# A change to a kernel

A Trainium2 kernel in raw Bass. Each change is traced through the code before it is run; then its result is given, and at the end why.

## The inputs

The reference program's inputs, by name, type and shape:

~~~text
x: float32 [128, 32, 256]
ctx_1024: float32 [128, 257, 256]
mask_1x1xSxS2_bk0: bool [1, 1, 32, 257]
L0_xattn_Wq: float32 [256, 256]
L0_xattn_bq: float32 [256]
L0_xattn_Wk: float32 [256, 256]
L0_xattn_bk: float32 [256]
L0_xattn_Wv: float32 [256, 256]
L0_xattn_bv: float32 [256]
L0_xattn_Wo: float32 [256, 256]
L0_xattn_bo: float32 [256]
L0_attn_W_in: float32 [256, 1024]
L0_attn_b_in: float32 [1024]
L0_attn_conv_w: float32 [512, 1, 4]
L0_attn_conv_b: float32 [512]
L0_attn_A: float32 [512, 16]
L0_attn_C: float32 [512, 16]
L0_attn_Dp: float32 [512]
L0_attn_W_out: float32 [512, 256]
L0_attn_b_out: float32 [256]
L0_ffn_gate_w: float32 [16, 256]
L0_ffn_e_bias: float32 [16]
L0_ffn_gate_proj: float32 [16, 128, 256]
L0_ffn_up_proj: float32 [16, 128, 256]
L0_ffn_down_proj: float32 [16, 256, 128]
L0_ffn_shared_gate_w: float32 [128, 256]
L0_ffn_shared_up_w: float32 [128, 256]
L0_ffn_shared_down_w: float32 [256, 128]
~~~

## The kernel

This version passes the check below. Parts that the changes do not touch are left out, as marked.

~~~python
import concourse.bass as bass
from concourse import mybir
from concourse.alu_op_type import AluOpType as ALU
from contextlib import ExitStack
F32 = mybir.dt.float32
F32R = mybir.dt.float32r
ACT = mybir.ActivationFunctionType
AX = mybir.AxisListType.X
P = 128
BATCH, SEQ, DM = 128, 32, 256
KEYS = 257
HEADS, DK = 16, 16
TOK = BATCH * SEQ
NT = TOK // P
CH = DM // P
BLK = 512
NB = TOK // BLK
TPB = BLK // P
BPB = BLK // SEQ
EI = 512
ECH = EI // P
NS = 16
TAPS = 4
# ... lines 24 to 27 left out
NEG = -3.0e38
SCALE = 0.25
PAIRS = BATCH // 2
PK = 2 * KEYS
WIN = 258
def wait(eng, sem, count):
    if isinstance(count, int) and count <= 0:
        return
    eng.wait_ge(sem, count)
class Chain:
    def __init__(self, eng, sem):
        self.eng, self.sem, self.base, self.n = eng, sem, 0, 0
    def at(self, base):
        self.base, self.n = base, 0
    def add(self, ins):
        self.n += 1
        ins.then_inc(self.sem, 1)
    def sync(self):
        wait(self.eng, self.sem, self.base + self.n)
# ... lines 47 to 51 left out
def split_matmul(nc, out, lhs, rhs, start, stop, **kw):
    nc.tensor.matmul(out, lhs[0], rhs[0], start=start, stop=False, **kw)
    nc.tensor.matmul(out, lhs[1], rhs[0], start=False, stop=False, **kw)
    return nc.tensor.matmul(out, lhs[0], rhs[1], start=False, stop=stop, **kw)
class Mem:
    def __init__(self, nc, ctx, tag):
        self.nc, self.ctx, self.tag = nc, ctx, tag
    def sb(self, name, shape, dt=F32):
        return self.ctx.enter_context(self.nc.sbuf_tensor(f"{self.tag}_{name}", shape, dt))
    def ps(self, name, shape=(P, 512)):
        return self.ctx.enter_context(self.nc.psum_tensor(f"{self.tag}_{name}", list(shape), F32))
    def sem(self, name):
        return self.ctx.enter_context(self.nc.semaphore(f"{self.tag}_{name}"))
def inverse_deviation(nc, tag, mv, rstd):
    with ExitStack() as ctx:
        m = Mem(nc, ctx, tag)
        ve, sd = m.sb("ve", [P, NT]), m.sb("sd", [P, NT])
        var_ready, sqrt_ready, rstd_ready = m.sem("var_ready"), m.sem("sqrt_ready"), m.sem("rstd_ready")
        block = ctx.enter_context(nc.Block())
        @block.vector
        def _(dve):
            nc.vector.tensor_scalar(ve[:, :], mv[:, :, 1], EPS, None, ALU.add).then_inc(var_ready, 1)
            dve.wait_ge(sqrt_ready, 1)
            nc.vector.reciprocal(rstd[:, :], sd[:, :]).then_inc(rstd_ready, 1)
            dve.wait_ge(rstd_ready, 1)
        @block.scalar
        def _(act):
            act.wait_ge(var_ready, 1)
            nc.scalar.activation(sd[:, :], ve[:, :], ACT.Sqrt).then_inc(sqrt_ready, 1)
def normalise_and_transpose(nc, tag, x_tok, mv, rstd, ident, xTh, xTl):
    with ExitStack() as ctx:
# ... lines 83 to 85 left out
        xn_ready, tp_ready = m.sem("xn_ready"), m.sem("tp_ready")
        hi_ready, lo_ready = m.sem("hi_ready"), m.sem("lo_ready")
        block = ctx.enter_context(nc.Block())
# ... lines 89 to 96 left out
        def low_part(dve, n, par):
            dve.wait_ge(hi_ready, n + 1)
            cols = bass.ds(n * BLK, BLK)
# ... lines 100 to 102 left out
        def _(dve):
            normalise(dve, 0, 0)
            normalise(dve, 1, 1)
            low_part(dve, 0, 0)
            with dve.Fori(0, NB // 2 - 1) as k:
                normalise(dve, k * 2 + 2, 0)
                low_part(dve, k * 2 + 1, 1)
                normalise(dve, k * 2 + 3, 1)
                low_part(dve, k * 2 + 2, 0)
            low_part(dve, NB - 1, 1)
            dve.wait_ge(lo_ready, NB)
# ... lines 114 to 123 left out
        def _(pe):
            transposes(pe, 0, 0)
            transposes(pe, 1, 1)
            with pe.Fori(0, NB // 2 - 1) as k:
                transposes(pe, k * 2 + 2, 0)
                transposes(pe, k * 2 + 3, 1)
        @block.scalar
        def _(act):
            with act.Fori(0, NB // 2) as k:
                for par in range(2):
                    n = k * 2 + par
                    act.wait_ge(tp_ready, n + 1)
                    nc.scalar.activation(xTh[:, :, bass.ds(n * BLK, BLK)], tp[par][:, :, :],
                                         ACT.Copy).then_inc(hi_ready, 1)
def set_up(nc, a, c):
    with ExitStack() as ctx:
# ... lines 140 to 145 left out
        x_in, w_in, b_in = m.sem("x_in"), m.sem("w_in"), m.sem("b_in")
        made, chain, aggr = m.sem("made"), m.sem("chain"), m.sem("aggr")
        block = ctx.enter_context(nc.Block())
        @block.sync
        def _(sp):
            sp.dma_start(c["x_tok"][:, :, :], a["x"].rearrange("(t p) d -> p t d", p=P)).then_inc(x_in, 16)
            for i, w in enumerate(("Wq", "Wk", "Wv")):
                sp.dma_start(w_raw[:, i, :, :], a[w].rearrange("(c p) n -> p c n", p=P)).then_inc(w_in, 16)
            sp.dma_start(c["w_o"][:, :, :], a["Wo"].rearrange("(c p) n -> p c n", p=P)).then_inc(b_in, 16)
        @block.scalar
        def _(act):
            act.dma_start(mask_i[:, :], a["mask"]).then_inc(b_in, 16)
            act.dma_start(c["b_qk"][:, :, :], a["b_qk"]).then_inc(b_in, 16)
            act.dma_start(c["b_v"][:, :], a["b_v"]).then_inc(b_in, 16)
            act.dma_start(c["b_o"][:, :], a["b_o"]).then_inc(b_in, 16)
        @block.gpsimd
        def _(pool):
            ch = Chain(pool, made)
            ch.add(pool.memset(c["ident"][:, :], 0.0))
            ch.add(pool.memset(c["head_rows"][:, :], 1.0))
            ch.sync()
            ch.link(pool.affine_select(out=c["ident"][:, :], in_=c["ident"][:, :], compare_op=ALU.not_equal,
                                       fill=1.0, base=0, pattern=[[-1, P]], channel_multiplier=1))
            ch.link(pool.affine_select(out=c["head_rows"][:, :], in_=c["head_rows"][:, :], compare_op=ALU.is_ge,
                                       fill=0.0, base=0, pattern=[[-DK, 8]], channel_multiplier=1))
            ch.link(pool.affine_select(out=c["head_rows"][:, :], in_=c["head_rows"][:, :], compare_op=ALU.is_ge,
                                       fill=0.0, base=DK - 1, pattern=[[DK, 8]], channel_multiplier=-1))
        @block.vector
        def _(dve):
# ... lines 175 to 182 left out
            dve.wait_ge(aggr, NT)
# ... lines 184 to 199 left out
            dve.wait_ge(aggr, 2 * NT)
def queries(nc, a, c, xTh, xTl):
    with ExitStack() as ctx:
# ... lines 203 to 208 left out
        S = {k: m.sem(k) for k in ("last_in", "rows_zero", "last_hi_ready", "last_lo_ready", "v_ready", "rows_ready",
                                   "rows_out")}
        q_ready, qh_ready, ql_ready, biased = m.sem("q_ready"), m.sem("qh_ready"), m.sem("ql_ready"), m.sem("biased")
        block = ctx.enter_context(nc.Block())
        @block.tensor
        def _(pe):
# ... lines 215 to 219 left out
            def block_of_queries(n):
                cols = bass.ds(n * BLK, BLK)
# ... lines 222 to 233 left out
        def _(act):
            with act.Fori(0, NB) as n:
                for o in range(CH):
                    act.wait_ge(q_ready, n * CH + o + 1)
                    nc.scalar.activation(c["qTh"][:, o, bass.ds(n * BLK, BLK)], qp[o][:, :], ACT.Identity,
                                         bias=c["b_qk"][:, 0, o:o + 1]).then_inc(qh_ready, 1)
        @block.sync
        def _(sp):
            sp.dma_start(last_raw[:, :, :], a["ctx_lastT"]).then_inc(S["last_in"], 16)
            sp.wait_ge(S["rows_ready"], 4)
            sp.dma_start(a["v_last"], v_rows[:, :, :]).then_inc(S["rows_out"], 16)
            sp.wait_ge(S["rows_out"], 16)
        @block.vector
        def _(dve):
# ... lines 248 to 254 left out
            for g in range(4):
                cols = slice(g * 64, (g + 1) * 64)
                nc.vector.tensor_tensor(v_rows[:, g, cols], vp[:, cols], c["b_v"][:, cols], ALU.add
                                        ).then_inc(S["rows_ready"], 1)
            with dve.Fori(0, NB) as n:
                for o in range(CH):
                    dve.wait_ge(qh_ready, n * CH + o + 1)
                    cols = bass.ds(n * BLK, BLK)
                    nc.vector.scalar_tensor_tensor(
                        out=c["qTl"][:, o, cols], in0=qp[o][:, :], scalar=c["b_qk"][:, 0, o:o + 1],
                        in1=c["qTh"][:, o, cols].bitcast(F32), op0=ALU.add, op1=ALU.subtract).then_inc(ql_ready, 1)
            dve.wait_ge(ql_ready, NB * CH)
        @block.gpsimd
        def _(pool):
            pool.memset(v_rows[:, :, :], 0.0).then_inc(S["rows_zero"], 1)
            pool.tensor_tensor(c["x_tok"][:, :, :], c["x_tok"][:, :, :],
                               c["b_o"][:, :].unsqueeze(1).to_broadcast([P, NT, DM]), ALU.add).then_inc(biased, 1)
            pool.wait_ge(biased, 1)
def attention(nc, a, c):
    with ExitStack() as ctx:
# ... lines 275 to 293 left out
        proj = [m.ps(f"proj{i}") for i in range(3)]
# ... lines 295 to 300 left out
        S = {k: m.sem(k) for k in (
# ... lines 302 to 307 left out
        block = ctx.enter_context(nc.Block())
        def load(sp, n, par):
            if not isinstance(n, int):
                n = sp.snap(n)
            wait(sp, S["proj_ready"], (n - 1) * NU)
# ... lines 313 to 323 left out
        def _(sp):
            load(sp, 0, 0)
            load(sp, 1, 1)
            sp.wait_ge(S["v_last_zero"], 2)
            load_last(sp, 0, 0)
            load_last(sp, 1, 1)
            with sp.Fori(1, PAIRS // 2) as k:
                load(sp, k * 2, 0)
                load_last(sp, k * 2, 0)
                load(sp, k * 2 + 1, 1)
                load_last(sp, k * 2 + 1, 1)
        def arrived(eng, n, par):
            eng.wait_ge(S[f"ctx_in{par}"], (n // 2 + 1 if isinstance(n, int) else turn[0] + 3 - par) * 16)
# ... lines 337 to 339 left out
        def pe_k(pe, n, par):
            pe.wait_ge(S["ctx_hi_ready"], n + 1)
            pe.wait_ge(S["ctx_lo_ready"], n + 1)
            for o in range(CH):
                for w, (lo, cols) in enumerate(((0, WIN), (WIN, PK - WIN))):
                    u = o * 2 + w
                    proj_free(pe, n, par, u)
                    bank = proj[u % 3]
# ... lines 348 to 352 left out
                    last.then_inc(S["proj_ready"], 1)
# ... lines 354 to 363 left out
        def pe_v(pe, n, par):
            for b in range(2):
                u = 4 + b
                proj_free(pe, n, par, u)
                bank = proj[u % 3]
# ... lines 369 to 374 left out
                last.then_inc(S["proj_ready"], 1)
        def pe_scores(pe, n, par, first, end):
            for i in range(first, end):
# ... lines 378 to 390 left out
                ci, q0 = g // 2, (g % 2) * P
# ... lines 392 to 431 left out
        def pe_out(pe, t):
            pe.wait_ge(S["oT_ready"], t * 4 + 4)
            wait(pe, S["x_ready"], t)
            for ci in range(CH):
                last = nc.tensor.matmul(yb, oT[:, ci, :], c["w_o"][:, ci, :], start=ci == 0, stop=ci == CH - 1)
            last.then_inc(S["y_ready"], 1)
# ... lines 438 to 455 left out
        def _(pe):
            pe_step(pe, 0, 0)
            pe_step(pe, 1, 1)
            with pe.Fori(0, PAIRS // 2 - 1) as k:
                turn[0] = k
                pe_step(pe, k * 2 + 2, 0)
                pe_step(pe, k * 2 + 3, 1, k)
            pe_transposes(pe, PAIRS - 1, 0)
            pe_transposes(pe, PAIRS - 1, 1)
            pe_last_transpose(pe, PAIRS - 1, True)
            for b in range(2):
                for g in range(2):
                    pe_av(pe, PAIRS - 1, 1, b, g)
            pe_out(pe, NT - 1)
        def act_k(act, n, par, u):
            act.wait_ge(S["proj_ready"], n * NU + u + 1)
# ... lines 472 to 474 left out
            lo, cols = ((0, WIN), (WIN, PK - WIN))[w]
            nc.scalar.activation(k_hi[:, o, lo:lo + cols], proj[u % 3][:, 0:cols], ACT.Identity,
                                 bias=c["b_qk"][:, 1, o:o + 1]).then_inc(S["k_hi_ready"], 1)
        def act_ctx(act, n, par):
            arrived(act, n, par)
            wait(act, S["proj_ready"], (n - 1) * NU)
            nc.scalar.activation(ctx_hi[par][:, :, :], ctx_raw[par][:, :, :], ACT.Copy
                                 ).then_inc(S["ctx_hi_ready"], 1)
        def act_pT(act, p, b):
            act.wait_ge(S["t_ready"], p * 4 + b * 2 + 1)
            wait(act, S["av_ready"], p * 2 + b - 1)
            nc.scalar.activation(pT[b][:, 0, :], tp[0][:, :], ACT.Copy).then_inc(S["pT0_ready"], 1)
        def act_exp(act, n, b):
            wait(act, S["inv_ready"], n * 2 + b - 1)
            for g in range(4):
                act.wait_ge(S["masked"], n * 8 + b * 4 + g + 1)
                nc.scalar.activation(prob[:, b, g, :], prob[:, b, g, :], ACT.Exp, bias=least[b][:, g:g + 1],
                                     scale=-1.0, accum_out=total[b][:, g:g + 1]).then_inc(S["exp_ready"], 1)
# ... lines 493 to 520 left out
        def _(act):
            act_ctx(act, 0, 0)
            act_step(act, 0, 0)
            act_step(act, 1, 1)
            with act.Fori(0, PAIRS // 2 - 2) as k:
                turn[0] = k
                act_step(act, k * 2 + 2, 0)
                act_step(act, k * 2 + 3, 1)
            act_step(act, PAIRS - 2, 0)
            act_step(act, PAIRS - 1, 1, False)
            act_norm(act, PAIRS - 1, 0, (1, 2, 3))
            act_norm(act, PAIRS - 1, 1, (0, 1, 2, 3))
            act_pT(act, PAIRS - 1, 0)
            act_pT(act, PAIRS - 1, 1)
# ... lines 535 to 552 left out
        def _(pool):
            for i in range(2):
                pool.memset(v_last[i][:, :, :], 0.0).then_inc(S["v_last_zero"], 1)
            pool_ctx(pool, 0, 0)
            pool_q(pool, 0, 0)
            pool_q(pool, 0, 1)
            pool_ctx(pool, 1, 1)
            pool_step(pool, 1, 1)
            with pool.Fori(0, PAIRS // 2 - 2) as k:
                turn[0] = k
                pool_step(pool, k * 2 + 2, 0)
                pool_step(pool, k * 2 + 3, 1)
            pool_step(pool, PAIRS - 2, 0)
            pool_step(pool, PAIRS - 1, 1, False)
        def dve_k(dve, n, par, u):
            dve.wait_ge(S["k_hi_ready"], n * 4 + u + 1)
            o, w = u // 2, u % 2
            lo, cols = ((0, WIN), (WIN, PK - WIN))[w]
# ... lines 571 to 578 left out
        def dve_v(dve, n, par, b):
            dve.wait_ge(S["proj_ready"], n * NU + 5 + b)
# ... lines 581 to 588 left out
        def dve_mask_max(dve, n, units):
            for i in units:
# ... lines 591 to 598 left out
                nc.vector.tensor_tensor_reduce(
                    out=prob[:, b, g, :], in0=sc[i % 3][:, off:off + KEYS], in1=c["mask_add"][:, :],
                    scale=-SCALE, scalar=-NEG, op0=ALU.add, op1=ALU.min, accum_out=least[b][:, g:g + 1]
# ... lines 602 to 610 left out
        def dve_o(dve, ch, p, ppar, b):
            ch.sync()
            o = o_ps[b].rearrange("p (g e q) -> p g e q", g=CH, e=2)
            if b == 0 and ppar == 0:
                wait(dve, S["y_ready"], so_far(p, ppar) - 1)
# ... lines 616 to 619 left out
        def dve_x(dve, ch, t, part):
            if t is None:
                return
            if part == 0:
                dve.wait_ge(S["y_ready"], t + 1)
                xt = c["x_tok"][:, bass.ds(t, 1), :].rearrange("p a d -> p (a d)")
                nc.vector.tensor_tensor(xt, yb, xt, ALU.add).then_inc(S["x_ready"], 1)
            elif part == 1:
                dve.wait_ge(S["x_ready"], t + 1)
# ... lines 629 to 671 left out
        def _(dve):
# ... lines 673 to 676 left out
            with dve.Fori(0, PAIRS // 2 - 2) as k:
# ... lines 678 to 685 left out
            dve_step(dve, ch, PAIRS - 1, 1, NT - 2)
# ... lines 687 to 692 left out
                dve_o(dve, ch, PAIRS - 1, 1, b)
            for part in range(4):
                dve_x(dve, ch, NT - 1, part)
            ch.sync()
HALF = 2
HB = NB // HALF
HTOK = TOK // HALF
HBATCH = BATCH // HALF
def recurrent_inputs(nc, a, c):
    with ExitStack() as ctx:
        m = Mem(nc, ctx, "rin")
        raw = m.sb("raw", [P, CH, 2 * EI])
        w_in, rest_in, split = m.sem("w_in"), m.sem("rest_in"), m.sem("split")
        block = ctx.enter_context(nc.Block())
        @block.sync
# ... lines 708 to 718 stand in the diff
            nc.vector.tensor_copy(c["wih"][:, :, :], raw[:, :, :]).then_inc(split, 1)
            dve.wait_ge(split, 1)
# ... lines 721 to 870 stand in the diff
                        ins = nc.vector.scalar_tensor_tensor(
# ... lines 872 to 884 stand in the diff
                    dve.wait_ge(S["op_ready"], ti + 1)
                    xt = c["x_tok"][:, bass.ds(ti, 1), :].rearrange("p a d -> p (a d)")
                    nc.vector.tensor_tensor(xt, op[t % 2][:, 0:DM], xt, ALU.add).then_inc(S["x_ready"], 1)
                    dve.wait_ge(S["x_ready"], ti + 1)
                    settle(nc, spot[0:1, (t % 2) * 2:(t % 2) * 2 + 1])
                    nc.vector.bn_stats(stats[:, :], xt).then_inc(S["stat_step"], 1)
                    dve.wait_ge(S["stat_step"], ti * 3 + 1)
                    settle(nc, spot[0:1, (t % 2) * 2 + 1:(t % 2) * 2 + 2])
                    nc.vector.bn_aggr(mv_tile[:, :], stats[:, :]).then_inc(S["stat_step"], 1)
# ... lines 894 to 918 stand in the diff
        m = Mem(nc, ctx, "rt")
        gw_raw = m.sb("gw_raw", [P, CH, P])
        gwh, gwl = m.sb("gwh", [P, CH, P], F32R), m.sb("gwl", [P, CH, P], F32R)
        e_bias = m.sb("e_bias", [P, NE])
        logT = m.sb("logT", [NE, TOK])
        score, choice = m.sb("score", [P, NT, NE]), m.sb("choice", [P, NT, NE])
        beats = m.sb("beats", [P, NT, NE])
        rank, grank = m.sb("rank", [P, NT, NE]), m.sb("grank", [P, NT, NG])
        pair = [m.sb(f"pair{i}", [P, NT, NG]) for i in range(8)]
        norm = [m.sb(f"norm{i}", [P, NT]) for i in range(2)]
        weight = c["weight"][:, :, 1:]
        lg = [m.ps(f"lg{i}") for i in range(2)]
        tk = m.ps("tk")
        S = {k: m.sem(k) for k in ("gw_in", "bias_in", "zeroed", "gw_ready", "lg_ready", "logT_ready", "tk_ready",
                                   "score_ready", "chain")}
        block = ctx.enter_context(nc.Block())
        @block.sync
        def _(sp):
            sp.wait_ge(S["zeroed"], 1)
            sp.dma_start(gw_raw[:, :, 0:NE], a["gate_wT"].rearrange("(c p) n -> p c n", p=P)).then_inc(S["gw_in"], 16)
            sp.dma_start(e_bias[:, :], a["e_bias"]).then_inc(S["bias_in"], 16)
        @block.gpsimd
        def _(pool):
            pool.memset(gw_raw[:, :, :], 0.0).then_inc(S["zeroed"], 1)
            for i in range(NG):
                last = pool.memset(grank[:, :, i:i + 1], float(NG - 1 - i))
            for i in range(NE):
                last = pool.memset(rank[:, :, i:i + 1], float(NE - 1 - i))
            last.then_inc(S["zeroed"], 1)
            pool.memset(c["weight"][:, :, 0:1], 1.0).then_inc(S["zeroed"], 1)
            pool.wait_ge(S["zeroed"], 3)
        @block.tensor
        def _(pe):
            pe.wait_ge(S["gw_ready"], 2)
            for n in range(NB):
                wait(pe, S["logT_ready"], n - 1)
                for ci in range(CH):
                    cols = slice(n * BLK, (n + 1) * BLK)
                    last = split_matmul(nc, lg[n % 2][:, :], (gwh[:, ci, :], gwl[:, ci, :]),
                                        (xTh[:, ci, cols], xTl[:, ci, cols]), ci == 0, ci == CH - 1)
                last.then_inc(S["lg_ready"], 1)
            pe.wait_ge(S["logT_ready"], NB)
            for t in range(NT):
# ... lines 962 to 965 left out
        def _(act):
            for n in range(NB):
                act.wait_ge(S["lg_ready"], n + 1)
                nc.scalar.activation(logT[:, n * BLK:(n + 1) * BLK], lg[n % 2][0:NE, :], ACT.Copy
                                     ).then_inc(S["logT_ready"], 1)
            act.wait_ge(S["tk_ready"], 1)
            nc.scalar.activation(score[:, :, :].rearrange("p t e -> p (t e)"), tk[:, :], ACT.Sigmoid
                                 ).then_inc(S["score_ready"], 1)
        @block.vector
        def _(dve):
# ... lines 976 to 1017 left out
def experts(nc, a, c, xTh, xTl, out):
    with ExitStack() as ctx:
# ... lines 1020 to 1029 left out
        up = [m.ps(f"up{i}") for i in range(2)]
        yp = m.ps("yp", (P, TPB, DM))
        S = {k: m.sem(k) for k in ("w_in0", "w_in1", "w_hi_ready", "w_lo_ready", "g_ready", "u_ready",
# ... lines 1033 to 1035 left out
        block = ctx.enter_context(nc.Block())
# ... lines 1037 to 1052 left out
        def _(sp):
            def load(e, par):
                if not isinstance(e, int):
                    e = sp.snap(e)
                wait(sp, S["w_lo_ready"], e - 1)
# ... lines 1058 to 1065 left out
            for b in range(NB):
                sp.wait_ge(S["x_ready"], of(NE, b) + 1)
                sp.dma_start(out[b * BLK:(b + 1) * BLK, :].rearrange("(t p) d -> p t d", p=P),
                             c["x_tok"][:, b * TPB:(b + 1) * TPB, :]).then_inc(S["stored"], 16)
            sp.wait_ge(S["stored"], NB * 16)
        @block.tensor
        def _(pe):
            def up_products(e, b, par, bpar):
                i = of(e, b)
                wait(pe, S["act_ready"], i - 1)
                wait(pe, S["h_ready"], i - 1)
                cols = bass.ds(b * BLK, BLK)
# ... lines 1078 to 1083 left out
            def down_product(i, par, bpar):
                pe.wait_ge(S["h_hi_ready"], i + 1)
                pe.wait_ge(S["h_lo_ready"], i + 1)
                wait(pe, S["x_ready"], i)
                for t in range(TPB):
                    hs = slice(t * P, (t + 1) * P)
                    last = split_matmul(nc, yp[:, t, :], (h_hi[bpar][:, hs], h_lo[bpar][:, hs]),
                                        (w_hi[par][:, WG:WG + WD], w_lo[par][:, WG:WG + WD]), True, True)
                last.then_inc(S["y_ready"], 1)
# ... lines 1093 to 1102 left out
        def _(act):
            def split(e, par):
                act.wait_ge(S["w_in%d" % par], pair_of(e) * 16)
                wait(act, S["y_ready"], (e - 1) * NB)
                nc.scalar.activation(w_hi[par][:, :], w_raw[par][:, :], ACT.Copy).then_inc(S["w_hi_ready"], 1)
            def block_of(i, bpar):
                act.wait_ge(S["g_ready"], i + 1)
                wait(act, S["h_ready"], i)
                nc.scalar.activation(act_g[:, :], gp[bpar][:, :], ACT.Silu).then_inc(S["act_ready"], 1)
                act.wait_ge(S["h_ready"], i + 1)
                wait(act, S["y_ready"], i - 1)
                nc.scalar.activation(h_hi[bpar][:, :], h[bpar][:, :], ACT.Copy).then_inc(S["h_hi_ready"], 1)
            def pair_of(e):
                return e // 2 + 1 if isinstance(e, int) else half[0] + 1
            half = [0]
# ... lines 1118 to 1135 left out
        def _(pool):
            def low(i, bpar):
                pool.wait_ge(S["h_hi_ready"], i + 1)
                nc.gpsimd.tensor_tensor(h_lo[bpar][:, :], h[bpar][:, :], h_hi[bpar][:, :].bitcast(F32), ALU.subtract
                                        ).then_inc(S["h_lo_ready"], 1)
            with pool.Fori(0, N * NB // 2) as k:
                low(k * 2, 0)
                low(k * 2 + 1, 1)
        @block.vector
        def _(dve):
            def prepare(e, par):
                wait(dve, S["y_ready"], (e - 1) * NB)
# ... lines 1148 to 1150 left out
            def hidden(i, bpar):
                dve.wait_ge(S["act_ready"], i + 1)
                dve.wait_ge(S["u_ready"], i + 1)
                wait(dve, S["h_lo_ready"], i - 1)
                nc.vector.tensor_tensor(h[bpar][:, :], act_g[:, :], up[bpar][:, :], ALU.mult).then_inc(S["h_ready"], 1)
            def add(e, i, b):
                dve.wait_ge(S["y_ready"], i + 1)
                for t in range(TPB):
                    ti = b * TPB + t
                    xt = c["x_tok"][:, bass.ds(ti, 1), :].rearrange("p a d -> p (a d)")
                    last = nc.vector.scalar_tensor_tensor(
                        out=xt, in0=yp[:, t, :], scalar=c["weight"][:, bass.ds(ti, 1), bass.ds(e, 1)].rearrange("p a b -> p (a b)"),
                        in1=xt, op0=ALU.mult, op1=ALU.add)
                last.then_inc(S["x_ready"], 1)
            def expert(e, par, more=True):
                i0 = of(e, 0)
                hidden(i0, 0)
                if not (isinstance(e, int) and e == 0):
                    add(e - 1, i0 - 1, NB - 1)
# ... lines 1170 to 1173 left out
                with dve.Fori(1, NB // 2) as k:
# ... lines 1175 to 1180 left out
            with dve.Fori(0, NE // 2 - 1) as k:
# ... lines 1182 to 1185 left out
            add(NE, N * NB - 1, NB - 1)
def build(nc, a, out):
    with ExitStack() as ctx:
        m = Mem(nc, ctx, "g")
        c = {"x_tok": m.sb("x_tok", [P, NT, DM]), "mv": m.sb("mv", [P, NT, 2]), "rstd": m.sb("rstd", [P, NT]),
             "ident": m.sb("ident", [P, P])}
        with ExitStack() as actx:
            ma = Mem(nc, actx, "c")
            for name, shape, dt in (
                    ("head_rows", [P, 8], F32), ("odd_even", [P, 2], F32),
                    ("mask_add", [P, KEYS], F32), ("b_qk", [P, 2, CH], F32),
                    ("b_v", [P, DM], F32), ("b_o", [P, DM], F32), ("w_o", [P, CH, DM], F32),
                    ("wh", [P, 3, CH, DM], F32R), ("wl", [P, 3, CH, DM], F32R),
                    ("qTh", [P, CH, TOK], F32R), ("qTl", [P, CH, TOK], F32R)):
                c[name] = ma.sb(name, shape, dt)
            set_up(nc, a, c)
            inverse_deviation(nc, "n1", c["mv"], c["rstd"])
            with ExitStack() as tctx:
                mt = Mem(nc, tctx, "xt1")
                xTh, xTl = mt.sb("xTh", [P, CH, TOK], F32R), mt.sb("xTl", [P, CH, TOK], F32R)
                normalise_and_transpose(nc, "nt1", c["x_tok"], c["mv"], c["rstd"], c["ident"], xTh, xTl)
                queries(nc, a, c, xTh, xTl)
            attention(nc, a, c)
        inverse_deviation(nc, "n2", c["mv"], c["rstd"])
# ... lines 1210 to 1223 stand in the diff
            xTh, xTl = me.sb("xTh", [P, CH, TOK], F32R), me.sb("xTl", [P, CH, TOK], F32R)
            c["weight"] = me.sb("weight", [P, NT, NE + 1])
            normalise_and_transpose(nc, "nt3", c["x_tok"], c["mv"], c["rstd"], c["ident"], xTh, xTl)
            routing(nc, a, c, xTh, xTl)
            experts(nc, a, c, xTh, xTl, out)
def kernel(**inputs):
    import numpy as np
    import concourse.bacc as bacc
    from concourse.bass_utils import run_bass_kernel_spmd as run
    def f(name):
        return np.asarray(inputs[name])
    def padded_bytes(v):
        return np.pad(v.view(np.uint8)[..., None], ((0, 0), (0, 0), (0, 3))).view(np.int32)[..., 0]
    def per_row(v, n):
        return v.reshape(n, P).T
    arrays = {
        "x": f("x").reshape(TOK, DM),
        "ctxT": f("ctx_1024").reshape(BATCH * KEYS, CH, P).transpose(2, 1, 0),
        "ctx_lastT": f("ctx_1024")[:, KEYS - 1].reshape(BATCH, CH, P).transpose(2, 1, 0),
        "mask": padded_bytes(np.tile(f("mask_1x1xSxS2_bk0")[0, 0], (4, 1))),
        "Wq": f("L0_xattn_Wq"), "Wk": f("L0_xattn_Wk"), "Wv": f("L0_xattn_Wv"), "Wo": f("L0_xattn_Wo"),
        "b_qk": np.stack([per_row(f("L0_xattn_bq"), CH), per_row(f("L0_xattn_bk"), CH)], axis=1),
        "b_v": np.broadcast_to(f("L0_xattn_bv"), (P, DM)),
        "b_o": np.broadcast_to(f("L0_xattn_bo"), (P, DM)),
    }
    def transposed(w):
        return w.reshape(w.shape[0], P, CH, P).transpose(0, 3, 2, 1)
# ... lines 1251 to 1257 stand in the diff
                                per_row(f("L0_attn_Dp"), ECH)], axis=1),
        "gate_wT": f("L0_ffn_gate_w").T, "e_bias": np.broadcast_to(f("L0_ffn_e_bias"), (P, NE)),
        "w_exp": np.concatenate([transposed(gate).reshape(NE + 1, P, -1), transposed(up).reshape(NE + 1, P, -1),
                                 down.transpose(0, 2, 1)], axis=2),
    }
    arrays = {f"in_{n}": np.ascontiguousarray(v) for n, v in arrays.items()}
    nc = bacc.Bacc("TRN2", target_bir_lowering=False, num_devices=1)
    a = {n[3:]: nc.dram_tensor(n, v.shape, mybir.dt.from_np(v.dtype), kind="ExternalInput").ap()
         for n, v in arrays.items()}
    a["v_last"] = nc.dram_tensor("v_last", (BATCH, 4, DM), F32, kind="Internal").ap()
    out = nc.dram_tensor("out", (TOK, DM), F32, kind="ExternalOutput").ap()
    build(nc, a, out)
    r = run(nc, [arrays], core_ids=[0])
    return np.asarray(r.results[0]["out"]).reshape(BATCH, SEQ, DM)
~~~

## The check

Each version is built for the chip and then run in the instruction-level simulator with its race detector on. The run must end, and the outputs must be finite and agree with the reference within bounds. A version can fail by a data race, a semaphore race, a deadlock, NaN or inf, wrong values, a read of memory that it has not written, or a refusal by the build. The simulator fills memory that was never written with NaN and refuses most reads of bytes that still belong to an earlier tile.

## Change 1, to the kernel above

~~~diff
--- before.py
+++ after.py
@@ -708,11 +708,10 @@
         def _(sp):
             sp.dma_start(raw[:, :, :], a["W_in"].rearrange("(c p) n -> p c n", p=P)).then_inc(w_in, 16)
             for name, src in (("A", a["A"].rearrange("(c p) n -> p c n", p=P)), ("C_T", a["C_T"]),
-                              ("w_out", a["W_out"].rearrange("(c p) n -> p c n", p=P)), ("cols", a["cols"]),
-                              ("b_out", a["b_out"])):
+                              ("w_out", a["W_out"].rearrange("(c p) n -> p c n", p=P)), ("cols", a["cols"])):
                 dst = c[name]
                 sp.dma_start(dst[tuple([slice(None)] * len(dst.shape))], src).then_inc(rest_in, 16)
-            sp.wait_ge(rest_in, 5 * 16)
+            sp.wait_ge(rest_in, 4 * 16)
         @block.vector
         def _(dve):
             dve.wait_ge(w_in, 16)
@@ -721,150 +720,196 @@
             nc.vector.tensor_tensor(c["wil"][:, :, :], raw[:, :, :], c["wih"][:, :, :].bitcast(F32), ALU.subtract
                                     ).then_inc(split, 1)
             dve.wait_ge(split, 2)
-def recurrent(nc, c, xTh, xTl):
+def recurrent(nc, a, c, xTh, xTl):
     with ExitStack() as ctx:
         m = Mem(nc, ctx, "rec")
         xpad = [m.sb(f"xpad{i}", [P, BPB, SEQ + TAPS - 1]) for i in range(2)]
-        conv = m.sb("conv", [P, ECH, HTOK])
-        gate = m.sb("gate", [P, ECH, HTOK])
+        conv = m.sb("conv", [P, ECH, TOK])
         state = m.sb("state", [P, HTOK])
-        step_sum = m.sb("step_sum", [NS, HBATCH])
+        rows = [slice(half * 32, half * 32 + NS) for half in range(HALF)]
+        step_sum = m.sb("step_sum", [P, HBATCH])
         y = m.sb("y", [P, ECH, BLK])
+        b_out = y[:, 0, 0:DM]
         spot = m.sb("spot", [1, 4])
         stats, mv_tile = m.sb("stats", [P, 6]), m.sb("mv_tile", [P, 2])
         proj = [m.ps(f"proj{i}") for i in range(2)]
         up = m.ps("up", (NS, 512))
         yp = [m.ps(f"yp{i}") for i in range(2)]
         op = [m.ps(f"op{i}") for i in range(2)]
-        S = {k: m.sem(k) for k in ("proj_ready", "x_part", "gate_part", "conv_start", "padded", "conv_step", "conv_ready", "up_ready", "u_ready",
-                                   "sum_ready", "h_ready", "yp_ready", "dir_ready", "gated", "op_ready", "x_ready",
-                                   "biased", "stat_step")}
+        S = {k: m.sem(k) for k in ("b_out_in", "proj_ready", "x_part", "conv_start", "padded", "conv_step", "conv_ready",
+                                   "up_ready", "u_ready", "sum_ready", "h_ready", "gate_ready", "sig_ready", "yp_ready",
+                                   "dir_ready", "gated", "y_ready", "op_ready", "x_ready", "biased", "stat_step")}
         block = ctx.enter_context(nc.Block())
         HY = BLK // 2
+        @block.sync
+        def _(sp):
+            sp.dma_start(b_out, a["b_out"]).then_inc(S["b_out_in"], 16)
         @block.tensor
         def _(pe):
+            def product(bank, e, cols):
+                for ci in range(CH):
+                    last = split_matmul(nc, bank[:, :], (c["wih"][:, ci, e * P:(e + 1) * P],
+                                                         c["wil"][:, ci, e * P:(e + 1) * P]),
+                                        (xTh[:, ci, cols], xTl[:, ci, cols]), ci == 0, ci == CH - 1)
+                return last
             def inputs(g, before=None):
-                cols = bass.ds(g * BLK, BLK)
                 for j in range(ECH):
-                    for bank, e, read in ((0, j, "x_part"), (1, ECH + j, "gate_part")):
-                        wait(pe, S[read], g * ECH + j)
-                        for ci in range(CH):
-                            last = split_matmul(nc, proj[bank][:, :], (c["wih"][:, ci, e * P:(e + 1) * P],
-                                                                       c["wil"][:, ci, e * P:(e + 1) * P]),
-                                                (xTh[:, ci, cols], xTl[:, ci, cols]), ci == 0, ci == CH - 1)
-                        last.then_inc(S["proj_ready"], 1)
+                    wait(pe, S["x_part"], g * ECH + j - 1)
+                    product(proj[j % 2], j, bass.ds(g * BLK, BLK)).then_inc(S["proj_ready"], 1)
                     if j == 1 and before is not None:
-                        state_inputs(*before)
-            def state_inputs(g, q):
+                        state_inputs(before)
+            def state_inputs(g):
                 pe.wait_ge(S["conv_ready"], g * ECH + ECH)
                 wait(pe, S["u_ready"], g)
                 for j in range(ECH):
-                    last = nc.tensor.matmul(up[:, :], c["A"][:, j, :], conv[:, j, bass.ds(q * BLK, BLK)],
+                    last = nc.tensor.matmul(up[:, :], c["A"][:, j, :], conv[:, j, bass.ds(g * BLK, BLK)],
                                             start=j == 0, stop=j == ECH - 1)
                 last.then_inc(S["up_ready"], 1)
-            def direct(g, q, js):
+            def gates(g, js):
+                for j in js:
+                    if isinstance(g, int) and g == 0 and j < 2:
+                        pe.wait_ge(S["x_part"], NB * ECH - 1 + j)
+                    else:
+                        pe.wait_ge(S["gated"], g * ECH + j - 1)
+                    product(proj[j % 2], ECH + j, bass.ds(g * BLK, BLK)).then_inc(S["gate_ready"], 1)
+            def direct(g, half, js):
                 for j in js:
                     wait(pe, S["dir_ready"], g * ECH + j - 1)
-                    nc.tensor.matmul(yp[j % 2][:, :], c["C_T"][:, j * P:(j + 1) * P],
-                                     state[:, bass.ds(q * BLK, BLK)], start=True, stop=True
+                    nc.tensor.matmul(yp[j % 2][:, :], c["C_T"][:, half, j * P:(j + 1) * P],
+                                     state[:, bass.ds((g - half * HB) * BLK, BLK)], start=True, stop=True
                                      ).then_inc(S["yp_ready"], 1)
             def outputs(g, ts):
-                pe.wait_ge(S["gated"], g * 2 * ECH + (ts[0] // 2 + 1) * ECH)
+                pe.wait_ge(S["y_ready"], g * 2 + ts[0] // 2 + 1)
                 for t in ts:
                     wait(pe, S["x_ready"], g * TPB + t - 1)
                     for j in range(ECH):
                         last = nc.tensor.matmul(op[t % 2][:, 0:DM], y[:, j, t * P:(t + 1) * P], c["w_out"][:, j, :],
                                                 start=j == 0, stop=j == ECH - 1)
                     last.then_inc(S["op_ready"], 1)
-            def step(g, q):
-                direct(g, q, (0, 1))
-                outputs(g - 1, (0, 1))
-                direct(g, q, (2, 3))
-                outputs(g - 1, (2, 3))
-            for half in range(HALF):
-                g0 = half * HB
-                inputs(g0)
-                inputs(g0 + 1, (g0, 0))
-                with pe.Fori(2, HB) as q:
-                    inputs(q + g0, (q + g0 - 1, q - 1))
-                state_inputs(g0 + HB - 1, HB - 1)
-                pe.wait_ge(S["h_ready"], half * SEQ + SEQ)
-                direct(g0, 0, (0, 1, 2, 3))
-                step(g0 + 1, 1)
-                with pe.Fori(2, HB) as q:
-                    step(q + g0, q)
-                outputs(g0 + HB - 1, (0, 1))
-                outputs(g0 + HB - 1, (2, 3))
+            def step(g, half):
+                for js in ((0, 1), (2, 3)):
+                    gates(g, js)
+                    direct(g, half, js)
+                    outputs(g - 1, js)
+            inputs(0)
+            with pe.Fori(1, NB) as g:
+                inputs(g, g - 1)
+            gates(0, (0, 1))
+            state_inputs(NB - 1)
+            pe.wait_ge(S["h_ready"], SEQ)
+            direct(0, 0, (0, 1))
+            gates(0, (2, 3))
+            direct(0, 0, (2, 3))
+            step(1, 0)
+            with pe.Fori(2, HB) as g:
+                step(g, 0)
+            pe.wait_ge(S["h_ready"], 2 * SEQ)
+            with pe.Fori(HB, NB) as g:
+                step(g, 1)
+            outputs(NB - 1, (0, 1))
+            outputs(NB - 1, (2, 3))
         @block.scalar
         def _(act):
             cv = c["cols"]
-            def inputs(g, q, before=None):
-                cols = bass.ds(q * BLK, BLK)
+            def inputs(g, before=None, steps=None):
+                cols = bass.ds(g * BLK, BLK)
                 for j in range(ECH):
-                    act.wait_ge(S["proj_ready"], g * 2 * ECH + 2 * j + 1)
+                    act.wait_ge(S["proj_ready"], g * ECH + j + 1)
                     wait(act, S["conv_ready"], g * ECH + j - 1)
                     nc.scalar.activation(xpad[j % 2][:, :, TAPS - 1:TAPS - 1 + SEQ],
-                                         proj[0][:, :].rearrange("p (b s) -> p b s", s=SEQ), ACT.Identity,
+                                         proj[j % 2][:, :].rearrange("p (b s) -> p b s", s=SEQ), ACT.Identity,
                                          bias=cv[:, j:j + 1]).then_inc(S["x_part"], 1)
-                    act.wait_ge(S["proj_ready"], g * 2 * ECH + 2 * j + 2)
-                    nc.scalar.activation(gate[:, j, cols], proj[1][:, :], ACT.Sigmoid, bias=cv[:, ECH + j:ECH + j + 1]
-                                         ).then_inc(S["gate_part"], 1)
+                    if steps is not None:
+                        recur(0, steps, j * 2)
                     act.wait_ge(S["x_part"], g * ECH + j + 1)
-                    nc.scalar.activation(conv[:, j, cols].rearrange("p (b s) -> p b s", s=SEQ), xpad[j % 2][:, :, 0:SEQ], ACT.Identity,
-                                         bias=cv[:, 8 + j:9 + j], scale=cv[:, 12 + j * TAPS:13 + j * TAPS]
-                                         ).then_inc(S["conv_start"], 1)
+                    nc.scalar.activation(conv[:, j, cols].rearrange("p (b s) -> p b s", s=SEQ), xpad[j % 2][:, :, 0:SEQ],
+                                         ACT.Identity, bias=cv[:, 8 + j:9 + j],
+                                         scale=cv[:, 12 + j * TAPS:13 + j * TAPS]).then_inc(S["conv_start"], 1)
                     if j == 1 and before is not None:
-                        state_inputs(*before)
-            def state_inputs(g, q):
+                        state_inputs(before, 0 if isinstance(before, int) and before < HB else half_now[0])
+                    if steps is not None:
+                        recur(0, steps, j * 2 + 1)
+            half_now = [0]
+            def state_inputs(g, half):
                 act.wait_ge(S["up_ready"], g + 1)
-                nc.scalar.activation(state[0:NS, bass.ds(q * BLK, BLK)], up[:, :], ACT.Copy).then_inc(S["u_ready"], 1)
-            hs = state[0:NS, :].rearrange("n (b s) -> n b s", s=SEQ)
+                nc.scalar.activation(state[rows[half], bass.ds((g - half * HB) * BLK, BLK)], up[:, :], ACT.Copy
+                                     ).then_inc(S["u_ready"], 1)
+            def recur(half, base, i):
+                s = base + i
+                if isinstance(s, int) and s < 0:
+                    return
+                hs = state[rows[half], :].rearrange("n (b s) -> n b s", s=SEQ)
+                if isinstance(s, int) and s == 0:
+                    act.wait_ge(S["u_ready"], (half + 1) * HB)
+                    nc.scalar.activation(hs[:, :, 0], hs[:, :, 0], ACT.Tanh).then_inc(S["h_ready"], 1)
+                else:
+                    act.wait_ge(S["sum_ready"], half * (SEQ - 1) + s)
+                    nc.scalar.activation(hs[:, :, bass.ds(s, 1)].rearrange("n b s -> n (b s)"),
+                                         step_sum[rows[half], :], ACT.Tanh).then_inc(S["h_ready"], 1)
+            def gates(g, js, steps=None):
+                for j in js:
+                    act.wait_ge(S["gate_ready"], g * ECH + j + 1)
+                    nc.scalar.activation(proj[j % 2][:, :], proj[j % 2][:, :], ACT.Sigmoid,
+                                         bias=cv[:, ECH + j:ECH + j + 1]).then_inc(S["sig_ready"], 1)
+                    if steps is not None:
+                        recur(1, steps, j * 2)
+                        recur(1, steps, j * 2 + 1)
+            def gated_block(g, part):
+                act.wait_ge(S["gated"], g * ECH + ECH)
+                wait(act, S["op_ready"], (g - 1) * TPB + part * 2 + 2)
+                nc.scalar.activation(y[:, :, part * HY:(part + 1) * HY], conv[:, :, bass.ds(g * BLK + part * HY, HY)],
+                                     ACT.Copy).then_inc(S["y_ready"], 1)
             act.wait_ge(S["padded"], 3)
-            for half in range(HALF):
-                g0 = half * HB
-                if half:
-                    act.wait_ge(S["yp_ready"], g0 * ECH)
-                    act.wait_ge(S["gated"], g0 * 2 * ECH)
-                inputs(g0, 0)
-                inputs(g0 + 1, 1, (g0, 0))
-                with act.Fori(2, HB) as q:
-                    inputs(q + g0, q, (q + g0 - 1, q - 1))
-                state_inputs(g0 + HB - 1, HB - 1)
-                act.wait_ge(S["u_ready"], g0 + HB)
-                nc.scalar.activation(hs[:, :, 0], hs[:, :, 0], ACT.Tanh).then_inc(S["h_ready"], 1)
-                with act.Fori(1, SEQ) as s:
-                    act.wait_ge(S["sum_ready"], s + half * (SEQ - 1))
-                    nc.scalar.activation(hs[:, :, bass.ds(s, 1)].rearrange("n b s -> n (b s)"), step_sum[:, :], ACT.Tanh
-                                         ).then_inc(S["h_ready"], 1)
+            inputs(0)
+            with act.Fori(1, HB) as g:
+                inputs(g, g - 1)
+            inputs(HB, HB - 1, -4)
+            half_now[0] = 1
+            with act.Fori(1, HB) as q:
+                inputs(q + HB, q + HB - 1, q * 8 - 4)
+            for i in range(4):
+                recur(0, SEQ - 4, i)
+            gates(0, (0, 1))
+            state_inputs(NB - 1, 1)
+            gates(0, (2, 3), -4)
+            act.wait_ge(S["biased"], 1)
+            gated_block(0, 0)
+            gated_block(0, 1)
+            for i in range(4):
+                recur(1, 4, i)
+            with act.Fori(1, HB) as g:
+                gates(g, (0, 1, 2, 3), g * 8)
+                gated_block(g, 0)
+                gated_block(g, 1)
+            with act.Fori(HB, NB) as g:
+                gates(g, (0, 1, 2, 3))
+                gated_block(g, 0)
+                gated_block(g, 1)
         @block.gpsimd
         def _(pool):
             pool.memset(state[:, :], 0.0).then_inc(S["padded"], 1)
             pool.memset(xpad[0][:, :, 0:TAPS - 1], 0.0).then_inc(S["padded"], 1)
             pool.memset(xpad[1][:, :, 0:TAPS - 1], 0.0).then_inc(S["padded"], 1)
+            pool.wait_ge(S["b_out_in"], 16)
             pool.tensor_tensor(c["x_tok"][:, :, :], c["x_tok"][:, :, :],
-                               c["b_out"][:, :].unsqueeze(1).to_broadcast([P, NT, DM]), ALU.add
+                               b_out.unsqueeze(1).to_broadcast([P, NT, DM]), ALU.add
                                ).then_inc(S["biased"], 1)
-            def gated(g, q):
-                for part in range(2):
-                    wait(pool, S["op_ready"], (g - 1) * TPB + part * 2 + 2)
-                    for j in range(ECH):
-                        pool.wait_ge(S["dir_ready"], g * ECH + j + 1)
-                        cols = bass.ds(q * BLK + part * HY, HY)
-                        nc.gpsimd.tensor_tensor(y[:, j, part * HY:(part + 1) * HY], conv[:, j, cols], gate[:, j, cols],
-                                                ALU.mult).then_inc(S["gated"], 1)
             for half in range(HALF):
-                g0 = half * HB
-                gated(g0, 0)
-                with pool.Fori(1, HB) as q:
-                    gated(q + g0, q)
+                hs = state[rows[half], :].rearrange("n (b s) -> n b s", s=SEQ)
+                with pool.Fori(1, SEQ) as s:
+                    pool.wait_ge(S["h_ready"], s + half * SEQ)
+                    nc.gpsimd.tensor_tensor(step_sum[rows[half], :],
+                                            hs[:, :, bass.ds(s, 1)].rearrange("n b s -> n (b s)"),
+                                            hs[:, :, bass.ds(s - 1, 1)].rearrange("n b s -> n (b s)"), ALU.add
+                                            ).then_inc(S["sum_ready"], 1)
         @block.vector
         def _(dve):
             dve.wait_ge(S["padded"], 3)
             cv = c["cols"]
-            def convolution(g, q):
+            def convolution(g):
                 for j in range(ECH):
                     dve.wait_ge(S["conv_start"], g * ECH + j + 1)
-                    acc = conv[:, j, bass.ds(q * BLK, BLK)].rearrange("p (b s) -> p b s", s=SEQ)
+                    acc = conv[:, j, bass.ds(g * BLK, BLK)].rearrange("p (b s) -> p b s", s=SEQ)
                     for i in range(1, TAPS):
                         if i > 1:
                             dve.wait_ge(S["conv_step"], (g * ECH + j) * (TAPS - 2) + i - 1)
@@ -872,13 +917,16 @@
                             out=acc, in0=xpad[j % 2][:, :, i:i + SEQ],
                             scalar=cv[:, 12 + j * TAPS + i:13 + j * TAPS + i], in1=acc, op0=ALU.mult, op1=ALU.add)
                         ins.then_inc(S["conv_ready"] if i == TAPS - 1 else S["conv_step"], 1)
-            def direct(g, q, js):
+            def gated(g, js):
                 for j in js:
+                    part = conv[:, j, bass.ds(g * BLK, BLK)]
                     dve.wait_ge(S["yp_ready"], g * ECH + j + 1)
-                    part = conv[:, j, bass.ds(q * BLK, BLK)]
                     nc.vector.scalar_tensor_tensor(
                         out=part, in0=part, scalar=cv[:, 28 + j:29 + j],
                         in1=yp[j % 2][:, :], op0=ALU.mult, op1=ALU.add).then_inc(S["dir_ready"], 1)
+                    dve.wait_ge(S["sig_ready"], g * ECH + j + 1)
+                    dve.wait_ge(S["dir_ready"], g * ECH + j + 1)
+                    nc.vector.tensor_tensor(part, proj[j % 2][:, :], part, ALU.mult).then_inc(S["gated"], 1)
             def outputs(g, ts):
                 for t in ts:
                     ti = g * TPB + t
@@ -894,25 +942,15 @@
                     dve.wait_ge(S["stat_step"], ti * 3 + 2)
                     nc.vector.tensor_copy(c["mv"][:, bass.ds(ti, 1), :].rearrange("p a d -> p (a d)"), mv_tile[:, :]
                                           ).then_inc(S["stat_step"], 1)
-            hs = state[0:NS, :].rearrange("n (b s) -> n b s", s=SEQ)
-            for half in range(HALF):
-                g0 = half * HB
-                convolution(g0, 0)
-                with dve.Fori(1, HB) as q:
-                    convolution(q + g0, q)
-                with dve.Fori(1, SEQ) as s:
-                    dve.wait_ge(S["h_ready"], s + half * SEQ)
-                    nc.vector.tensor_tensor(step_sum[:, :], hs[:, :, bass.ds(s, 1)].rearrange("n b s -> n (b s)"),
-                                            hs[:, :, bass.ds(s - 1, 1)].rearrange("n b s -> n (b s)"), ALU.add
-                                            ).then_inc(S["sum_ready"], 1)
-                dve.wait_ge(S["biased"], 1)
-                direct(g0, 0, (0, 1, 2, 3))
-                with dve.Fori(1, HB) as q:
-                    direct(q + g0, q, (0, 1))
-                    outputs(q + g0 - 1, (0, 1))
-                    direct(q + g0, q, (2, 3))
-                    outputs(q + g0 - 1, (2, 3))
-                outputs(g0 + HB - 1, (0, 1, 2, 3))
+            with dve.Fori(0, NB) as g:
+                convolution(g)
+            gated(0, (0, 1, 2, 3))
+            dve.wait_ge(S["biased"], 1)
+            with dve.Fori(1, NB) as g:
+                for js in ((0, 1), (2, 3)):
+                    gated(g, js)
+                    outputs(g - 1, js)
+            outputs(NB - 1, (0, 1, 2, 3))
             dve.wait_ge(S["stat_step"], NT * 3)
 def routing(nc, a, c, xTh, xTl):
     with ExitStack() as ctx:
@@ -1210,14 +1248,14 @@
         with ExitStack() as rctx:
             mr = Mem(nc, rctx, "r")
             for name, shape, dt in (
-                    ("A", [P, ECH, NS], F32), ("C_T", [P, EI], F32), ("w_out", [P, ECH, DM], F32),
-                    ("cols", [P, 32], F32), ("b_out", [P, DM], F32),
+                    ("A", [P, ECH, NS], F32), ("C_T", [P, HALF, EI], F32), ("w_out", [P, ECH, DM], F32),
+                    ("cols", [P, 32], F32),
                     ("wih", [P, CH, 2 * EI], F32R), ("wil", [P, CH, 2 * EI], F32R)):
                 c[name] = mr.sb(name, shape, dt)
             recurrent_inputs(nc, a, c)
             xTh, xTl = mr.sb("xTh", [P, CH, TOK], F32R), mr.sb("xTl", [P, CH, TOK], F32R)
             normalise_and_transpose(nc, "nt2", c["x_tok"], c["mv"], c["rstd"], c["ident"], xTh, xTl)
-            recurrent(nc, c, xTh, xTl)
+            recurrent(nc, a, c, xTh, xTl)
         inverse_deviation(nc, "n3", c["mv"], c["rstd"])
         with ExitStack() as ectx:
             me = Mem(nc, ectx, "e")
@@ -1251,7 +1289,8 @@
     gate, up, down = (np.concatenate([f(f"L0_ffn_shared_{s}")[None], f(f"L0_ffn_{r}")])
                       for s, r in (("gate_w", "gate_proj"), ("up_w", "up_proj"), ("down_w", "down_proj")))
     arrays |= {
-        "W_in": f("L0_attn_W_in"), "A": f("L0_attn_A"), "C_T": np.pad(f("L0_attn_C").T, ((0, P - NS), (0, 0))), "W_out": f("L0_attn_W_out"),
+        "W_in": f("L0_attn_W_in"), "A": f("L0_attn_A"),
+        "C_T": np.stack([np.pad(f("L0_attn_C").T, ((i * 32, P - NS - i * 32), (0, 0))) for i in range(2)], axis=1), "W_out": f("L0_attn_W_out"),
         "b_out": np.broadcast_to(f("L0_attn_b_out"), (P, DM)),
         "cols": np.concatenate([per_row(f("L0_attn_b_in"), 8), per_row(f("L0_attn_conv_b"), ECH),
                                 f("L0_attn_conv_w").reshape(ECH, P, TAPS).transpose(1, 0, 2).reshape(P, -1),
~~~

### Trace

1. Hunks in order.
 - Loader: `b_out` leaves the list, and the `rest_in` wait falls to 4*16.
 - `recurrent` buffers: `gate` goes and `conv` covers TOK. `rows` are partitions 0..15 and 32..47, `step_sum` is [P, 64], and `b_out` aliases `y[:, 0, 0:DM]`. New semaphores are `b_out_in`, `gate_ready`, `sig_ready` and `y_ready`.
 - PE: `proj[j % 2]` serves input products and later gate products; `direct` takes `half`.
 - ACT: both recurrences are interleaved, the sigmoid runs in place in PSUM, and copies go to `y`.
 - Pool: takes over the step sums. DVE: takes over the gating.
 - Allocation and host: `C_T` becomes [P, 2, EI] with zero padding.

2. Loader count. Four DMAs remain (A, C_T, w_out, cols), 64 in all, which matches `4 * 16`. The new DMA into `b_out` increments its own `b_out_in` by 16. Pool waits 16 before reading `b_out`. The other writer of `y` is ACT's `gated_block`, first run after `act.wait_ge(S["biased"], 1)`. The alias is ordered.

3. Space, in bytes per partition.
 - x_tok 32768, mv 256, rstd 128, ident 512: 33664.
 - A 256, C_T 4096, w_out 4096, cols 128, wih and wil 16384: 24960.
 - xTh and xTl: 65536.
 - conv 65536, state 8192, step_sum 256, y 8192, xpad 4480, small ones 48: 86704.
 - The sum is 210864 against about 208 KiB. It fits with about 2 KiB left. PSUM has 2+1+2+2 = 7 banks.

4. Input products, NB = 8, ECH = 4. Item k = g*4+j writes `proj[k % 2]` after `x_part` >= k-1, so item k-2 has been read. For k=2 that is 1, and for k=31 it is 30. ACT writes `xpad` after `conv_ready` >= k-1, so DVE has finished k-2. These close.

5. Gate products. For g=0, j=0 the wait is `x_part` >= 31, where item 30 was the last user of proj[0]. For j=1 it is 32. Later ones wait `gated` >= g*4+j-1: at g=0, j=2 this is 1, so DVE has finished with proj[0]. ACT's in-place sigmoid follows `gate_ready`, and DVE's read follows `sig_ready`. No two engines meet in one bank here. The sigmoid output is fp32, a legal PSUM write.

6. Recurrence indices.
 - Half 0: `inputs(HB, HB - 1, -4)` gives s = -4..3, negatives returning. q=1,2,3 give bases 4, 12, 20, up to s=27, and the final four give 28..31.
 - At s=0, j=2 of that call, `state_inputs(3, 0)` has already been issued at j=1, and the wait is `u_ready` >= 4.
 - Half 1: `gates(0, (2, 3), -4)` gives 0..3, then 4..7, then g=1..3 give 8..31.
 - `sum_ready` thresholds are s and 31+s, and Pool makes 31 per half, so they agree. Pool's wait `h_ready` >= s + half*32 means step s-1 exists, and ACT has by then read `step_sum`.

7. Can the engines deadlock at the start of the second phase? PE needs `h_ready` >= 32, which ACT reaches using only Pool sums and inputs already produced. Gate products 2 and 3 need `gated` >= 1 and 2, made by DVE from `direct(0, 0, (0, 1))` and the first two sigmoids. ACT's `gated_block(0, …)` needs gated 4, which follows from gates 2 and 3. `outputs(0, …)` needs `y_ready`, issued before ACT begins gates(1). Nothing circular appears.

8. What does `direct` read from `state`? The moving operand is `state[:, bass.ds((g - half * HB) * BLK, BLK)]`: all 128 partitions, so partitions 32..47 too, even for half 0. The stationary operand `c["C_T"][:, half, …]` is zero in those rows for half 0. The product ignores the value, but the bytes are still read. Which writes to partitions 32..47 can be under way then?

9. First trip. The PE order is direct(0,0,(0,1)), gates(0,(2,3)), direct(0,0,(2,3)). ACT in `gates(0, (2, 3), -4)` waits `gate_ready` >= 3, given by the j=2 gate product, before the last two direct matmuls. After that sigmoid comes `recur(1, -4, 4)`, s=0. Its only wait is `u_ready` >= 8, and it writes `hs[:, :, 0]`, partitions 32..47, columns 0, 32, …, 2016. Next is s=1, waiting `sum_ready` >= 32. Meanwhile PE reads columns 0..511 of the same partitions in direct(0,0,(2,3)). Columns 0, 32, …, 480 overlap.

10. Does anything order the pair? PE waits `h_ready` >= 32 (half 0 complete) and `dir_ready`. Neither concerns half 1. For the other direction, ACT would need `yp_ready` or something following it. `gate_ready` 3 covers only the PE work up to that product: direct(0,0,(0,1)) is covered, since the Trainium skill's TensorE page has matmuls finish in program order, but direct(0,0,(2,3)) is later. ACT's j=3 sigmoid waits `gate_ready` 4, also earlier than those matmuls. So the s=0 write is unordered with the read.

11. A middle trip confirms it. In step(1,0), PE issues gates(1,(0,1)) and then direct(1,0,(0,1)), reading columns 512..1023 on all partitions. ACT, after `gate_ready` 5, writes s=8 and 9 in partitions 32..47, columns 512+8 and so on among them. Its `sum_ready` wait comes from Pool, which knows nothing of these matmuls. The same holds at g=2 and g=3. Only `pe.wait_ge(S["h_ready"], 2 * SEQ)`, before the second half, orders PE behind the half 1 writes. The architecture page of the Trainium skill says engines run in parallel and only semaphores order them.

12. Would values go wrong instead? Rows 32..47 hold finite tanh values or projections, and C_T is zero there, so the product stays right. The memset of `state` precedes everything through `padded`, so no NaN enters.

13. Remaining places. `up` at partitions 0..15 is copied by ACT to 32..47, both starts on quadrants. `outputs` reads `y` after `y_ready`; ACT rewrites `y` after `op_ready` >= (g-1)*4+part*2+2. `conv` is read by `gated_block` after `gated` g*4+4. These close.

14. The forecast rests on step 9: half 0's direct matmuls read partitions 32..47 while ACT writes the half 1 recurrence there, with no semaphore between. It is a read-write overlap on every schedule and numerically harmless, so the race detector is what should stop the run. No other fault was found.

Verdict before the run: it fails with a data race (chance of passing: 13 in 100).

### Result

The version failed with a data race.

~~~text
RaceCondition: Single-core race (core 0)
WRITE(rec_state) without proper synchronization with prior op READ(rec_state) which is PE instruction #9314, but this WRITE is only synchronized with PE instructions through #9306.
Prior Instruction I-3223 :  PE Matmult wait:S[rec_dir_ready]>=2 out=[dt.float32@rec_yp1_set:[[512, 128], [1, 512]]] in=[dt.float32@rec_state_set:[[2048, 128], [1, 512]], dt.float32@r_C_T_set+384:[[1024, 128], [1, 128]]] start_tensor_calc=True stop_tensor_calc=True tile_size=(128, 128) tile_position=(0, 0)  update:S[rec_yp_ready]++1
Current Instruction I-3805 : ACT Activation wait:S[rec_u_ready]>=8 out=[dt.float32@rec_state_set+65536:[[2048, 16], [32, 64]]] in=[dt.float32@rec_state_set+65536:[[2048, 16], [32, 64]], 0, 1, 0] func=ActivationFunctionType.Tanh  update:S[rec_h_ready]++1
~~~

## Trying a fix

Step 9 found this: Matmult #9314 reads `rec_state` on 128 partitions while the Tanh after `rec_u_ready`>=8 writes at +65536, partition 32; ACT knows PE only through #9306. Half 0 needs partitions 0..31 alone, so narrowing both operands removes the overlap in every half 0 trip.

~~~diff
--- before.py
+++ after.py
@@ -776,6 +776,7 @@
                 for j in js:
                     wait(pe, S["dir_ready"], g * ECH + j - 1)
-                    nc.tensor.matmul(yp[j % 2][:, :], c["C_T"][:, half, j * P:(j + 1) * P],
-                                     state[:, bass.ds((g - half * HB) * BLK, BLK)], start=True, stop=True
+                    used = P if half else 32
+                    nc.tensor.matmul(yp[j % 2][:, :], c["C_T"][0:used, half, j * P:(j + 1) * P],
+                                     state[0:used, bass.ds((g - half * HB) * BLK, BLK)], start=True, stop=True
                                      ).then_inc(S["yp_ready"], 1)
             def outputs(g, ts):
~~~

Half 0 products now read only partitions 0..31, complete at `h_ready` 32, while ACT writes 32..47. Half 1 keeps its full read behind `h_ready` 64. Rows 16..31 are zero from the memset, so values stay; no count or space changes. Both operands still start at partition 0. The risks are the build's handling of a 32-row product and a second race hidden behind the first; both look small. Chance of passing: 86 in 100.

The patched version passed the check.

The run confirms that narrowing half 0's `direct` to partitions 0..31 cures the fault for the check and leaves no second fault that it reports; the patched version was not run on a chip. No wait is added and the overlap of the recurrence with half 0's products is kept. It gives up only the full-height product in half 0. Half 1 still reads all partitions, behind `h_ready` >= 64, so nothing there needs mending.

## Why change 1 failed

The rule that decides the case is the one the trace takes from the skill's architecture page: engines run in parallel, and only semaphores order them. A matmul reads every partition that its operand names, whatever weights meet them. Before the change ACT waited `yp_ready` >= `g0 * ECH` before the second half touched `state`. By the code a chip should be unharmed by the failing version: the rows in question meet zeros in `C_T` and hold finite values (not run).

On a chip. Only the checker objects to this; by the code and the pages no harm to the result on a chip follows (not run).

The trace in hindsight. Step 9 decided it and named the very pair in the message.

Step 11 is false in "Only `pe.wait_ge(S["h_ready"], 2 * SEQ)`, before the second half, orders PE behind the half 1 writes". `outputs(0, (0, 1))` waits `y_ready` >= 1, which ACT reaches after issuing s=0..3, and s=1 already needs Pool's sum, which needs s=0; so later direct matmuls are behind some half 1 writes. The quoted wait orders PE behind all 32.

The failing run settles the race of steps 9 and 10. It stopped there, so it did not show the overlaps at g=1 to 3 of step 11 or the harmless values of step 12. The patched version removes those overlaps too.

To carry over. When two recurrences on different partitions of one tensor are made to overlap, check every matmul whose operand names partitions of both: zero weights keep the sum right while those partitions hold finite values, but do not order the read against the other half's writes. Either order the pair by a semaphore or narrow the operand to the partitions that the product needs.
